# A change to a kernel

A Trainium2 kernel in raw Bass. Each change is traced through the code before it is run; then its result is given, and at the end why.

## The inputs

From the reference program:

~~~python
kernel_name = 'mk_seq_postln_d2_jaxref_r8_3ea232'
~~~

The reference program's inputs, by name, type and shape:

~~~text
L0_attn_x: float32 [4, 512, 256]
L0_attn_wq: float32 [256, 256]
L0_attn_wk: float32 [256, 64]
L0_attn_wv: float32 [256, 64]
L0_attn_wo: float32 [256, 256]
L0_attn_sink: float32 [1, 16, 1, 1]
L0_ffn_w_gate: int8 [256, 1024]
L0_ffn_w_up: int8 [256, 1024]
L0_ffn_w_down: int8 [1024, 256]
L0_ffn_s_gate: float32 [1024]
L0_ffn_s_up: float32 [1024]
L0_ffn_s_down: float32 [256]
L1_attn_w_qkv: float32 [768, 256]
L1_attn_b_qkv: float32 [768]
L1_attn_w_out: float32 [256, 256]
L1_attn_b_out: float32 [256]
L1_ffn_gate_w: float32 [16, 256]
L1_ffn_w1: bfloat16 [16, 176, 256]
L1_ffn_w2: bfloat16 [16, 256, 176]
L1_ffn_w3: bfloat16 [16, 176, 256]
L1_ffn_sw1: bfloat16 [352, 256]
L1_ffn_sw2: bfloat16 [256, 352]
L1_ffn_sw3: bfloat16 [352, 256]
~~~

## The kernel

This version passes the check below. Parts that the changes do not touch are left out, as marked.

~~~python
import numpy as np
import concourse.bass as bass
from concourse import mybir
from contextlib import ExitStack
F32, F32R, BF16 = mybir.dt.float32, mybir.dt.float32r, mybir.dt.bfloat16
I8, I32, U32 = mybir.dt.int8, mybir.dt.int32, mybir.dt.uint32
ALU = mybir.AluOpType
ACT = mybir.ActivationFunctionType
AX = mybir.AxisListType
P = 128
B, T, C = 4, 512, 256
NT, KC = T // P, C // P
H, HD = 16, 16
KVH0 = 4
HALF_WINDOW = 64
NG, GH = 4, 4
NQKV = (C + 2 * KVH0 * HD, 3 * C)
QKH = (H + KVH0, 2 * H)
INTER = 1024
NI = INTER // P
E, I = 16, 176
SHARED = 2
# ... lines 23 to 28 stand in the diff
SCALE = HD ** -0.5
MASKED = -1e30
STACK = 64
SHIFT = 3 * HD
PAIRS = H // 2
# ... lines 34 to 47 left out
    return [(q0, middle, q0 + HALF_WINDOW - kt * P, 1), (middle, q0 + n, 0, -1)]
PARTS = ([[(0, 0), (1, 192)], [(2, 0), (3, 256)]],
# ... lines 50 to 56 stand in the diff
MAX_HEADS = tuple([min(GH, 512 // query_tile_keys(l, t)[1]) for t in range(NT)] for l in (0, 1))
MAX_ITEMS = tuple([(t, j) for t in range(NT) for j in range(GH // MAX_HEADS[l][t])] for l in (0, 1))
# ... lines 59 to 61 left out
    def __init__(self, sem, per, primed=0, before=0):
        self.sem, self.per, self.primed, self.before = sem, per, primed, before
# ... lines 64 to 79 left out
def rotary_tables():
    half = HD // 2
    inv = (np.float32(1.0) / np.float32(10000.0) ** (np.arange(half, dtype=np.float32) / np.float32(half))).astype(np.float32)
    f = np.arange(T, dtype=np.float32)[:, None] * inv[None, :]
    c, s = np.cos(f).astype(np.float32), np.sin(f).astype(np.float32)
# ... lines 85 to 91 stand in the diff
    def sb(name, shape, dt=F32):
        return scope[-1].enter_context(nc.sbuf_tensor(name, shape, dt))
    def signal(name, per, primed=0):
        return Signal(ctx.enter_context(nc.semaphore(name)), per, primed)
# ... lines 96 to 103 stand in the diff
        ident_r = sb("ident_r", [P, P], F32R)
        ident_b = sb("ident_b", [P, P], BF16)
        band = sb("band", [P, 256], BF16)
        causal_q = sb("causal_q", [P, P], BF16)
        rot = sb("rot", [P, NT, 2, HD])
        carry = sb("carry", [P, 8])
        carry_p = sb("carry_p", [P, 2 * NG * 3])
        idle_b = sb("idle_b", [P, 512], BF16)
# ... lines 112 to 127 stand in the diff
        y_tmp = sb("y_tmp", [P, 2, C])
        gw_raw = sb("gw_raw", [P, KC, E])
# ... lines 130 to 141 left out
        su_sb = sb("su_sb", [P, NI])
        sd_sb = sb("sd_sb", [P, C])
# ... lines 144 to 150 stand in the diff
        wqkv_s, wo_s = [wqkv0_s, wqkv1_s], [wo0_s, wo1_s]
        attn_scope = ExitStack()
        scope.append(attn_scope)
        prob = sb("prob", [P, PROB_BUFS, GH, 512])
# ... lines 155 to 159 left out
        shift_row = sb("shift_row", [GH, 2, T], F32R)
# ... lines 161 to 181 left out
        w13_sb = sb("w13_sb", [P, NE, KC, 2 * I], F32R)
# ... lines 183 to 185 left out
        idxf = sb("idxf", [P, TT, 2])
        tsum = sb("tsum", [P, TT])
        topw_all = sb("topw_all", [P, TT, 2])
        slot_f = sb("slot_f", [P, TT, 2])
        slot = sb("slot", [P, TT, 2], U32)
        w2_sb = sb("w2_sb", [IH, NE, 2, C], F32R)
        y_all = sb("y_all", [P, TT, C])
# ... lines 193 to 200 left out
        pos_hot = sb("pos_hot", [P, TT, 2, E])
        past = sb("past", [P, NS, E])
# ... lines 203 to 215 stand in the diff
        scope.pop()
        phase2.close()
        def tile_of(buffer, width, l, t):
# ... lines 219 to 225 stand in the diff
            return tile_of(rot_s, QKH[l] * HD, l, t)
        HEAD_STEPS = NT + 2
        N1 = len(PARTS[1])
        HEAD_SLOT = NG + 2 - HEAD_STEPS // N1
        assert HEAD_STEPS % N1 == 0 and HEAD_SLOT >= NG
        w_in = [signal(f"w_in{i}", 0) for i in range(4)]
        consts_in = signal("consts_in", 0)
# ... lines 233 to 237 left out
        x0_in = signal("x0_in", 16)
# ... lines 239 to 247 left out
        sh_tr, sh_out = (staged(n, NG, NG) for n in ("sh_tr", "sh_out"))
        sh_row = [staged(f"sh_row{g}", 2 * 16, 2 * 16) for g in range(NG)]
        scored, exped = (staged(n, *[NG * GH * len(PARTS[l]) for l in (0, 1)]) for n in ("scored", "exped"))
# ... lines 251 to 262 left out
        zero_x = signal("zero_x", 0)
# ... lines 264 to 268 left out
        slotted, owned = signal("slotted", 0), signal("owned", 0)
        scattered = signal("scattered", 0)
        U = SHARED * TT
        xg_tr, xg_hi, xg_lo, sh_up, sh_silu, sh_h, sh_htr, sh_hhi, sh_hlo, sh_down, sh_y = (signal(n, 0) for n in (
            "xg_tr", "xg_hi", "xg_lo", "sh_up", "sh_silu", "sh_h", "sh_htr", "sh_hhi", "sh_hlo", "sh_down", "sh_y"))
        xs_in = [signal(f"xs_in{r}", 0) for r in range(4)]
# ... lines 275 to 283 stand in the diff
            raw = (wqkv0, wo0, wqkv1, wo1)
# ... lines 285 to 291 stand in the diff
                        sp.wait_ge(*sh_out[l].at(b, g + 1))
                        for parity in (0, 1):
                            sp.dma_start(qT[STACK * parity + SHIFT:STACK * parity + SHIFT + 1, 2 * g:2 * g + 2, :].bitcast(F32),
# ... lines 295 to 307 stand in the diff
                load(q, q)
            for m in range((NS - 4) // 4):
                for r in range(4):
# ... lines 311 to 316 stand in the diff
            sp.wait_ge(y_out.sem, 16 * B)
        @block.gpsimd
        def _(pool):
            n_made = [0]
            def then(ins):
# ... lines 322 to 327 stand in the diff
            pool.dma_start(wg_sb[:], w_gate.bitcast(I8).rearrange("(k p) n -> p k n", p=P)).then_inc(w_int8.sem, 16)
            pool.dma_start(wu_sb[:], w_up.bitcast(I8).rearrange("(k p) n -> p k n", p=P)).then_inc(w_int8.sem, 16)
            pool.dma_start(wd_sb[:], w_down.bitcast(I8).rearrange("(k p) n -> p k n", p=P)).then_inc(w_int8.sem, 16)
            then(pool.tensor_copy(ident_r[:], ident[:]))
            then(pool.memset(ident_b[:], 0.0))
            then(pool.affine_select(out=ident_b[:], in_=ident_b[:], compare_op=ALU.not_equal, fill=1.0, base=0,
                                    pattern=[[-1, P]], channel_multiplier=1))
            then(pool.memset(band[:], 0.0))
            then(pool.affine_select(out=band[:], in_=band[:], compare_op=ALU.is_ge, fill=MASKED, base=0,
                                    pattern=[[1, 256]], channel_multiplier=-1))
            then(pool.affine_select(out=band[:], in_=band[:], compare_op=ALU.is_ge, fill=MASKED, base=2 * HALF_WINDOW,
                                    pattern=[[-1, 256]], channel_multiplier=1))
            then(pool.memset(causal_q[:], 0.0))
            then(pool.affine_select(out=causal_q[:], in_=causal_q[:], compare_op=ALU.is_ge, fill=MASKED, base=0,
                                    pattern=[[-1, P]], channel_multiplier=1))
# ... lines 343 to 346 left out
            then(pool.memset(ones_b[:], 1.0))
            then(pool.memset(tri[:], 0.0))
            then(pool.affine_select(out=tri[:], in_=tri[:], compare_op=ALU.is_ge, fill=1.0, base=0,
                                    pattern=[[-1, P]], channel_multiplier=1))
            then(pool.iota(iota_s[:], pattern=[[P, NS]], base=0, channel_multiplier=0,
# ... lines 352 to 362 stand in the diff
            assert n_made[0] == MADE
            def project_rest(b, l, t):
                nh, kvh = QKH[l], (KVH0, H)[l]
# ... lines 366 to 369 left out
                pool.tensor_tensor(out=rot_c[:, 0:nh * HD].rearrange("p (h d) -> p h d", d=HD),
                                   in0=qkv_tile(l, t)[:, 0:nh * HD].rearrange("p (h d) -> p h d", d=HD),
                                   in1=cos, op=ALU.mult).then_inc(cosd[l].sem, 1)
# ... lines 373 to 378 left out
            def batch(b, last):
# ... lines 380 to 384 left out
                for l in (0, 1):
                    if l == 1:
                        for t in range(NT):
                            project_rest(b, 1, t)
                        if last:
                            pool.dma_start(w13_sb[:, E:NE, :, :], w13[:, E:NE, :, :]).then_inc(shared_in.sem, 16)
# ... lines 391 to 397 left out
                    for g in range(NG):
                        for p, part in enumerate(PARTS[l]):
                            buf = (g * len(PARTS[l]) + p) % PROB_BUFS
                            pool.wait_ge(*exped[l].at(b, (g * len(PARTS[l]) + p + 1) * GH))
                            c = (l * NG + g) * 3 + p
                            pool.tensor_tensor(out=carry_p[:, c:c + 1], in0=neg_half[:], in1=neg_half[:], op=ALU.add)
                            for kt, col in part:
                                q0, n = key_tile_queries(l, kt)
                                for lo_q, hi_q, base, sign in unseen(l, kt):
                                    sel = prob[:, buf, :, col + lo_q - q0:col + hi_q - q0]
                                    ins = pool.affine_select(out=sel, in_=sel, compare_op=ALU.is_ge, fill=0.0, base=base,
                                                             pattern=[[0, GH], [sign, hi_q - lo_q]], channel_multiplier=-sign)
# ... lines 410 to 412 left out
                    if l == 1 and last:
                        pool.wait_ge(*scored[1].at(b, NG * GH * len(PARTS[1])))
# ... lines 415 to 418 left out
                    if l == 0:
                        for m in range(NI):
                            pool.wait_ge(*f_hi.at(b, m + 1))
                            pool.tensor_tensor(out=fT[:, 1, m, :], in0=fuse_sb[:, m % 2, :],
                                               in1=fT[:, 0, m, :].bitcast(F32), op=ALU.subtract).then_inc(f_lo.sem, 1)
                        rstd_of(1)
            for k in range(HEAD_STEPS):
                head_step(0, k)
            for b in range(B - 1):
                batch(b, False)
# ... lines 429 to 468 stand in the diff
            act.dma_start(bqkv_sb[:], b_qkv.partition_broadcast(P)).then_inc(consts_in.sem, 16)
            act.dma_start(bout_sb[:], b_out.partition_broadcast(P)).then_inc(consts_in.sem, 16)
            act.dma_start(gw_raw[:], gate_w.rearrange("(k p) e -> p k e", p=P)).then_inc(gw_in.sem, 16)
            dst = (wqkv_s[0], wo_s[0], wqkv_s[1], wo_s[1])
            def load_table(i, func):
                act.activation(table_out[:, i:i + 1], table_in[:], func)
            def weights_hi(i):
                act.wait_ge(w_in[i].sem, 16)
                act.activation(dst[i][:, 0, :, :], w_raw[i][:], ACT.Copy).then_inc(w_hi.sem, 1)
# ... lines 478 to 485 stand in the diff
                act.activation(xT[:, 0, :, t * P:(t + 1) * P],
                               ps[:, bank0 + t % 2, 0:C].rearrange("p (k q) -> p k q", k=KC),
                               ACT.Copy).then_inc(hi[n].sem, 1)
            def logits_out(turn):
                act.wait_ge(*logits.at(turn, 1))
                act.activation(logit_all[:, turn * NT:(turn + 1) * NT, :], ps[:, 0, 0:NT * E].rearrange("p (t e) -> p t e", e=E), ACT.Copy).then_inc(logit_kept.sem, 1)
            def head_step(b, k):
                if k < NT:
                    split_hi(b, "x0", k, bank0=0)
                if 1 <= k <= NT:
                    act.wait_ge(*qkv[0].at(b, k))
                    act.activation(qkv_tile(0, k - 1), ps[:, 2, 0:NQKV[0]], ACT.Copy).then_inc(qkv_out[0].sem, 1)
            def stack(b, l, t):
                act.wait_ge(*roped[l].at(b, t + 1))
# ... lines 500 to 506 stand in the diff
                nk = QKH[l] - H
                k = rot_tile(l, t)[:, C:C + nk * HD].rearrange("p (h d) -> p h d", d=HD)
                if l == 1:
                    kd = k_st[:, :, 0:4 * HD].rearrange("p h (r d) -> p h r d", r=2)[:, :, :, 0:HD]
                    act.activation(kd, k.unsqueeze(2).to_broadcast([P, H, 2, HD]), ACT.Copy).then_inc(st_hi[l].sem, 1)
                else:
# ... lines 513 to 515 left out
                    act.activation(kk[:, :, :, 2 * HD:3 * HD], kb, ACT.Copy).then_inc(st_hi[l].sem, 1)
                if t >= 1:
                    stack_out(b, l, t - 1)
            def stack_out(b, l, t):
                act.wait_ge(*q_tr[l].at(b, t + 1))
                act.activation(qT[:, :, t * P:(t + 1) * P], ps[:, 2:4, :].rearrange("p a (n q) -> p (a n) q", q=P),
                               ACT.Copy).then_inc(q_out[l].sem, 1)
                n_blk = (KVH0, PAIRS)[l]
                act.wait_ge(*k_tr[l].at(b, t + 1))
                act.activation(kT[STACK:P, 1:2 * n_blk:2, t * P:(t + 1) * P],
                               ps[STACK:P, K_BANK[l]:K_BANK[l] + 2, :].rearrange("p a (n q) -> p (a n) q", q=P)[:, 0:n_blk, :],
                               ACT.Copy).then_inc(k_odd[l].sem, 1)
            def batch(b, last):
                def attention(l):
# ... lines 530 to 535 left out
                        stack_out(b, 1, NT - 1)
                    def shift_out(g):
# ... lines 538 to 548 stand in the diff
                            act.wait_ge(*o_tr[l].at(b, g))
                        act.activation(oT[:], ps[:, 6, :], ACT.Copy).then_inc(oT_out[l].sem, 1)
                    for s in range(NG + 2):
# ... lines 552 to 561 left out
                        for p in range(n_parts):
                            n = PART_COLS[l][p]
                            part = g * n_parts + p
                            if part >= PROB_BUFS:
                                act.wait_ge(*pv[l].at(b, part - PROB_BUFS + 1))
# ... lines 567 to 579 stand in the diff
                                    oT_copy(g - 1)
                            if l == 1 and s >= HEAD_SLOT and not last:
                                head_step(b + 1, (s - HEAD_SLOT) * N1 + p)
                    if l == 0:
                        load_table(0, ACT.Silu)
# ... lines 585 to 590 left out
                for m in range(NI):
# ... lines 592 to 594 left out
                    act.activation(gate_sb[:, m % 2, :], ps[:, m % 2, :], ACT.Silu,
                                   scale=sg_sb[:, m:m + 1]).then_inc(silued.sem, 1)
                    if m >= 1:
                        act.wait_ge(*fused.at(b, m))
                        act.activation(fT[:, 0, m - 1, :], fuse_sb[:, (m - 1) % 2, :], ACT.Copy).then_inc(f_hi.sem, 1)
                act.wait_ge(*fused.at(b, NI))
                act.activation(fT[:, 0, NI - 1, :], fuse_sb[:, (NI - 1) % 2, :], ACT.Copy).then_inc(f_hi.sem, 1)
# ... lines 602 to 617 left out
            act.activation(gw_s[:, 0, :, :], gw_raw[:], ACT.Copy).then_inc(gw_split.sem, 1)
# ... lines 619 to 624 left out
            act.wait_ge(*logit_kept.at(B - 1, 1))
            act.activation(score[:], logit_all[:], ACT.Exp, scale=-1.0).then_inc(exp_l.sem, 1)
            load_table(2, ACT.Silu)
            def shared_in_hi(t):
                act.wait_ge(xg_tr.sem, t + 1)
                act.activation(xgT[:, 0, :, t % 4 * P:(t % 4 + 1) * P],
                               ps[:, (2, 7)[t % 2], 0:C].rearrange("p (k q) -> p k q", k=KC), ACT.Copy).then_inc(xg_hi.sem, 1)
            shared_in_hi(0)
            shared_in_hi(1)
            for u in range(U + 1):
                if u % 2 == 0 and u // 2 + 2 < TT:
                    shared_in_hi(u // 2 + 2)
                if u < U:
                    act.wait_ge(sh_up.sem, u + 1)
                    act.activation(act_a[:, u % 2, :], ps[:, u % 2, 0:I], ACT.Silu).then_inc(sh_silu.sem, 1)
                if u >= 1:
                    act.wait_ge(sh_htr.sem, u)
# ... lines 642 to 647 stand in the diff
                    act.activation(xsT[:, r % 2, 0, :, :], ps[:, 3 + r % 2, 0:C].rearrange("p (k n) -> p k n", k=KC),
                                   ACT.Copy).then_inc(xs_hi.sem, 1)
# ... lines 650 to 652 left out
                if on(2):
                    act.wait_ge(e_htr.sem, q - 1)
# ... lines 655 to 673 stand in the diff
                                  in0=ps[:, bank0 + t % 2, 0:C].rearrange("p (k q) -> p k q", k=KC),
                                  in1=xT[:, 0, :, t * P:(t + 1) * P].bitcast(F32),
                                  op=ALU.subtract).then_inc(lo[n].sem, 1)
            def rope(b, l, t):
# ... lines 678 to 691 left out
                dve.tensor_tensor(out=rot_tile(l, t), in0=rot_tile(l, t), in1=rot_c[:, 0:nh * HD],
                                  op=ALU.add).then_inc(roped[l].sem, 1)
            def stack(b, l, t):
                nk = QKH[l] - H
# ... lines 696 to 702 stand in the diff
                if l == 1:
                    dve.tensor_tensor(out=k_st[:, :, HD:2 * HD], in0=k, in1=k_st[:, :, 0:HD].bitcast(F32),
                                      op=ALU.subtract).then_inc(st_lo[l].sem, 1)
                else:
                    kk = k_st[:, 0:2 * KVH0, :].rearrange("p (h r) s -> p h r s", r=2)
                    dve.tensor_tensor(out=kk[:, :, :, HD:2 * HD], in0=k.unsqueeze(2).to_broadcast([P, KVH0, 2, HD]),
                                      in1=kk[:, :, :, 0:HD].bitcast(F32), op=ALU.subtract).then_inc(st_lo[l].sem, 1)
# ... lines 710 to 722 left out
            def batch(b, last):
                steps = [0]
                def then(ins, carrier=False):
                    steps[0] += 1
                    ins.then_inc(dve_step.sem, 1)
                    dve.wait_ge(*dve_step.at(b, steps[0]))
                    if carrier:
                        dve.memset(carry[:, 0:1], 0.0)
# ... lines 731 to 760 left out
                def attention(l):
# ... lines 762 to 790 left out
                    for s in range(NG + 2):
                        if s < NG:
                            for i, (t, j) in enumerate(MAX_ITEMS[l]):
# ... lines 794 to 797 left out
                                dve.tensor_reduce(out=negmax[:, t, s * GH + j * mh:s * GH + (j + 1) * mh],
                                                  in_=ps[:, k % 3, 0:mh * n].rearrange("p (h n) -> p h n", n=n),
                                                  axis=AX.X, op=ALU.max, negate=True).then_inc(maxed[l].sem, 1)
# ... lines 801 to 861 left out
            for s in (0, 1):
                ins = dve.tensor_tensor(out=hot_all[:, :, s, :], in0=iota_e[:].unsqueeze(1).to_broadcast([P, TT, E]),
# ... lines 864 to 866 left out
            dve.tensor_tensor(out=chosen[:], in0=hot_all[:, :, 0, :], in1=hot_all[:, :, 1, :], op=ALU.add).then_inc(counted.sem, 1)
# ... lines 868 to 877 left out
            after(dve.tensor_tensor(out=tile_inc[:], in0=tile_inc[:], in1=room[:].unsqueeze(2).to_broadcast([P, E, TT]), op=ALU.add))
            after(dve.tensor_tensor(out=pos[:], in0=ps[:, 5, 0:TT * E].rearrange("p (t e) -> p t e", e=E),
                                    in1=tile_inc[:].rearrange("p e t -> p t e"), op=ALU.add))
            for s in (0, 1):
                ins = dve.tensor_tensor(out=pos_hot[:, :, s, :], in0=pos[:], in1=hot_all[:, :, s, :], op=ALU.mult)
# ... lines 883 to 888 stand in the diff
            after(dve.tensor_reduce(out=owner_f[:], in_=past[:], axis=AX.X, op=ALU.add))
            dve.tensor_scalar(out=owner[:], in0=owner_f[:], scalar1=float(E - 1), scalar2=None, op0=ALU.min).then_inc(owned.sem, 1)
            def shared_in_lo(t):
                dve.wait_ge(xg_hi.sem, t + 1)
                dve.tensor_tensor(out=xgT[:, 1, :, t % 4 * P:(t % 4 + 1) * P],
                                  in0=ps[:, (2, 7)[t % 2], 0:C].rearrange("p (k q) -> p k q", k=KC),
                                  in1=xgT[:, 0, :, t % 4 * P:(t % 4 + 1) * P].bitcast(F32),
                                  op=ALU.subtract).then_inc(xg_lo.sem, 1)
            shared_in_lo(0)
            shared_in_lo(1)
            for u in range(U + 2):
                if u % 2 == 0 and u // 2 + 2 < TT:
                    shared_in_lo(u // 2 + 2)
                if u < U:
                    dve.wait_ge(sh_silu.sem, u + 1)
                    dve.tensor_tensor(out=h_sb[:, u % 2, :], in0=ps[:, u % 2, I:2 * I], in1=act_a[:, u % 2, :],
                                      op=ALU.mult).then_inc(sh_h.sem, 1)
                if 1 <= u <= U:
                    dve.wait_ge(sh_hhi.sem, u)
                    dve.tensor_tensor(out=hT[:, (u - 1) % 2, 1, :, :],
                                      in0=ps[0:IH, 3 + (u - 1) % 2, 0:2 * P].rearrange("p (k q) -> p k q", k=2),
                                      in1=hT[:, (u - 1) % 2, 0, :, :].bitcast(F32), op=ALU.subtract).then_inc(sh_hlo.sem, 1)
# ... lines 911 to 923 stand in the diff
                                      op=ALU.mult).then_inc(e_h.sem, 1)
                if on(2):
                    dve.wait_ge(e_hhi.sem, q - 1)
                    dve.tensor_tensor(out=hT[:, (r - 2) % 2, 1, :, :], in0=ps[0:IH, 5 + (r - 2) % 2, 0:2 * P].rearrange("p (k n) -> p k n", k=2),
                                      in1=hT[:, (r - 2) % 2, 0, :, :].bitcast(F32), op=ALU.subtract).then_inc(e_hlo.sem, 1)
                if on(3):
                    dve.wait_ge(e_down.sem, q - 2)
                    if not (isinstance(q, int) and q - 3 < 4):
                        dve.wait_ge(ys_kept[(r - 3) % 4].sem, before(3) * 16)
                    dve.tensor_copy(ys_sb[:, (r - 3) % 4, :], ps[:, (2, 7)[(r - 3) % 2], 0:C]).then_inc(e_y.sem, 1)
            run_steps(dve, vector_step)
            n_y = [0]
            def y_then(ins):
# ... lines 937 to 960 stand in the diff
            pe.wait_ge(w_lo.sem, 1)
# ... lines 962 to 996 left out
            def stack_tr(b, l, t):
# ... lines 998 to 1001 left out
                elif l == 0:
# ... lines 1003 to 1009 stand in the diff
                if t >= 1:
# ... lines 1011 to 1264 left out
            def tensor_step(q, r, on, before):
# ... lines 1266 to 1290 left out
                if on(3):
                    e = expert_of(q, 3)
                    pe.wait_ge(e_hlo.sem, q - 2)
                    if not (first and q < 5):
                        pe.wait_ge(e_y.sem, q - 4)
                    for part in (0, 1):
                        for k in (0, 1):
                            ins = pe.matmul(ps[:, (2, 7)[(r - 3) % 2], 0:C], hT[:, (r - 3) % 2, part, k, :], w2_sb[:, bass.ds(e, 1), k, :],
                                            start=(part + k == 0), stop=(part + k == 2))
                    ins.then_inc(e_down.sem, 1)
                steps_done.append(q)
            pe.wait_ge(owned.sem, 1)
            pe.wait_ge(w13_in.sem, 16 * E // 4)
# ... lines 1304 to 1318 stand in the diff
        "wo1": g["L1_attn_w_out"].T, "b_out": g["L1_attn_b_out"], "gate_w": g["L1_ffn_gate_w"].T,
        "rotary": rotary_tables(),
    }
    w1 = np.concatenate([g["L1_ffn_w1"], g["L1_ffn_sw1"].reshape(SHARED, I, C)])
    w3 = np.concatenate([g["L1_ffn_w3"], g["L1_ffn_sw3"].reshape(SHARED, I, C)])
# ... lines 1324 to 1338 left out
~~~

## The check

Each version is built for the chip and then run in the instruction-level simulator with its race detector on. The run must end, and the outputs must be finite and agree with the reference within bounds. A version can fail by a data race, a semaphore race, a deadlock, NaN or inf, wrong values, a read of memory that it has not written, or a refusal by the build. The simulator fills memory that was never written with NaN and refuses most reads of bytes that still belong to an earlier tile.

## Change 1, to the kernel above

~~~diff
--- before.py
+++ after.py
@@ -23,6 +23,7 @@
 NE = E + SHARED
 IH = I // 2
 TOK = B * T
+CX = C + 2
 TT = B * NT
 NS = (2 * TOK + E * (P - 1)) // P
 EPS = 1e-5
@@ -50,7 +51,6 @@
          [[(0, 0)], [(1, 0), (3, 384)], [(2, 0)]])
 PART_COLS = tuple([sum(key_tile_queries(l, kt)[1] for kt, _ in part) for part in PARTS[l]] for l in (0, 1))
 PROB_BUFS = 3
-BACK_BUFS = 6
 IDLE_HEAD, IDLE_TAIL, IDLE_FFN = 10, 4, 4
 PV_LAG = 6
 SHIFT_AT = 2
@@ -85,7 +85,7 @@
     cos = np.stack([c, c], -1).reshape(T, HD)
     sin = np.stack([-s, s], -1).reshape(T, HD)
     return np.ascontiguousarray(np.concatenate([cos, sin], 1))
-def build(nc, x, wqkv0, wo0, sink, sink_jg, w_gate, w_up, w_down, s_gate, s_up, s_down,
+def build(nc, x, wqkv0, wo0, sink, w_gate, w_up, w_down, s_gate, s_up, s_down,
           wqkv1, b_qkv, wo1, b_out, gate_w, w13, w2, rotary, out):
     ctx = ExitStack()
     scope = [ctx]
@@ -96,8 +96,8 @@
     def staged(name, *raises):
         sem = ctx.enter_context(nc.semaphore(name))
         return [Signal(sem, sum(raises), 0, sum(raises[:i])) for i in range(len(raises))]
-    xs_dram = nc.dram_tensor("slot_x", (NS * P, C), F32, kind="Internal").ap()
-    ys_dram = nc.dram_tensor("slot_y", (NS * P, C), F32, kind="Internal").ap()
+    xs_dram = nc.dram_tensor("slot_x", (NS * P, CX), F32, kind="Internal").ap()
+    ys_dram = nc.dram_tensor("token_y", (2 * TOK + 2 * P, C), F32, kind="Internal").ap()
     with ctx:
         ps = ctx.enter_context(nc.psum_tensor("ps", [P, 8, 512], F32))
         ident = sb("ident", [P, P])
@@ -112,16 +112,15 @@
         table_in, table_out = sb("table_in", [P, 1]), sb("table_out", [P, 4])
         neg_half = sb("neg_half", [P, 1])
         sink4 = sb("sink4", [P, H])
-        neg_sink = sb("neg_sink", [GH, NG])
         iota_e = sb("iota_e", [P, E])
-        zeros = sb("zeros", [P, C])
+        empty = sb("empty", [P, CX])
         tri = sb("tri", [P, P], BF16)
         ones_b = sb("ones_b", [P, P], BF16)
         scan_keep = sb("scan_keep", [P, E, TT])
         ones_e = sb("ones_e", [P, E])
         iota_s = sb("iota_s", [P, NS])
         logit_all = sb("logit_all", [P, TT, E])
-        x_all = sb("x_all", [P, TT, C])
+        x_all = sb("x_all", [P, TT, CX])
         wo1_s = sb("wo1_s", [P, 2, KC, C], F32R)
         bout_sb = sb("bout_sb", [P, C])
         xT = sb("xT", [P, 2, KC, T], F32R)
@@ -144,7 +143,7 @@
         v_aug0 = sb("v_aug0", [P, NT, KVH0, 32])
         wqkv1_s = sb("wqkv1_s", [P, 2, KC, NQKV[1]], F32R)
         bqkv_sb = sb("bqkv_sb", [P, 3 * C])
-        q_st = sb("q_st", [P, H, STACK], F32R)
+        q_st = [sb(f"q_st{l}", [P, H, STACK], F32R) for l in (0, 1)]
         kT = sb("kT", [P, H, T], F32R)
         k_st = sb("k_st", [P, H, STACK], F32R)
         v_aug = [v_aug0, sb("v_aug1", [P, NT, H, 32])]
@@ -203,13 +202,15 @@
         owner_f = sb("owner_f", [P, NS])
         owner = sb("owner", [P, NS], I32)
         xgT = sb("xgT", [P, 2, KC, T], F32R)
-        xs_sb = sb("xs_sb", [P, 4, C])
+        xs_sb = sb("xs_sb", [P, 4, CX])
         xsT = sb("xsT", [P, 2, 2, KC, P], F32R)
         act_a = sb("act_a", [P, 2, I])
         h_sb = sb("h_sb", [P, 2, I])
         hT = sb("hT", [IH, 2, 2, 2, P], F32R)
         ys_sb = sb("ys_sb", [P, 4, C])
-        back = sb("back", [P, BACK_BUFS, 2, C])
+        diag_w = sb("diag_w", [P, TT, 2, P])
+        y_row = sb("y_row", [P, 8], U32)
+        shift2 = sb("shift2", [P, TT])
         mv2 = sb("mv2", [P, TT, 2])
         stats2 = sb("stats2", [P, TT, 6])
         rstd2 = sb("rstd2", [P, TT])
@@ -219,7 +220,7 @@
             o = (t if l == 0 else t % 2) * width
             return buffer[:, o:o + width]
         def x_tile(b, t):
-            return x_all[:, b * NT + t, :]
+            return x_all[:, b * NT + t, 0:C]
         def qkv_tile(l, t):
             return tile_of(qkv_sb, NQKV[l], l, t)
         def rot_tile(l, t):
@@ -275,9 +276,14 @@
         ys_kept = [signal(f"ys_kept{r}", 0) for r in range(4)]
         xs_tr, xs_hi, xs_lo, e_up, e_silu, e_h, e_htr, e_hhi, e_hlo, e_down, e_y = (
             signal(n, 0) for n in ("xs_tr", "xs_hi", "xs_lo", "e_up", "e_silu", "e_h", "e_htr", "e_hhi", "e_hlo", "e_down", "e_y"))
-        back_in = [signal(f"back_in{r}", 0) for r in range(BACK_BUFS)]
+        dst_put = signal("dst_put", 0)
+        diag_put = signal("diag_put", 0)
+        back_in = [signal(f"back_in{g}", 0) for g in range(B)]
         y_step = signal("y_step", 0)
-        y_var, y_rstd, y_norm, y_out = (signal(n, 0) for n in ("y_var", "y_rstd", "y_norm", "y_out"))
+        y_sum, y_var, y_rstd, y_shift, y_norm, y_out = (signal(n, 0) for n in ("y_sum", "y_var", "y_rstd", "y_shift", "y_norm", "y_out"))
+        empty_in = signal("empty_in", 0)
+        tok_in = signal("tok_in", 0)
+        back = w13_sb[:].rearrange("p e k n -> p (e k n)")[:, 0:TT * 2 * C].bitcast(F32).rearrange("p (t k c) -> p t k c", t=TT, k=2)
         block = ctx.enter_context(nc.Block())
         @block.sync
         def _(sp):
@@ -285,7 +291,7 @@
             for i in range(4):
                 sp.dma_start(w_raw[i][:], raw[i].rearrange("(k p) n -> p k n", p=P)).then_inc(w_in[i].sem, 16)
             x_tiles = x.rearrange("b (t p) c -> b p t c", p=P)
-            sp.dma_start(x_all[:, 0:NT, :], x_tiles[0]).then_inc(x0_in.sem, 16)
+            sp.dma_start(x_all[:, 0:NT, 0:C], x_tiles[0]).then_inc(x0_in.sem, 16)
             def batch(b, last):
                 for l in (0, 1):
                     for g in range(NG):
@@ -295,13 +301,14 @@
                                          shift_row[parity:GH:2, g % 2, :].bitcast(F32)).then_inc(sh_row[g][l].sem, 16)
                     if l == 0 and not last:
                         sp.wait_ge(*x0_in.at(b, 16))
-                        sp.dma_start(x_all[:, (b + 1) * NT:(b + 2) * NT, :], x_tiles[b + 1]).then_inc(x0_in.sem, 16)
+                        sp.dma_start(x_all[:, (b + 1) * NT:(b + 2) * NT, 0:C], x_tiles[b + 1]).then_inc(x0_in.sem, 16)
             for b in range(B - 1):
                 batch(b, False)
             batch(B - 1, True)
             def load(q, r):
                 if not (isinstance(q, int) and q < 4):
                     sp.wait_ge(xs_tr.sem, q - 3)
+                    sp.wait_ge(dst_put.sem, q - 3)
                 sp.dma_start(xs_sb[:, r, :], xs_dram.rearrange("(s p) c -> s p c", p=P)[q]).then_inc(xs_in[r].sem, 16)
             sp.wait_ge(scattered.sem, 16 * 2 * TT)
             for q in range(4):
@@ -311,6 +318,11 @@
                     load(m * 4 + (4 + r), r)
             for q in range(4 + (NS - 4) // 4 * 4, NS):
                 load(q, q % 4)
+            y_rows = ys_dram[0:2 * TOK, :].rearrange("(t p k) c -> p t k c", p=P, k=2)
+            for r in range(4):
+                sp.wait_ge(ys_kept[r].sem, 16 * len(range(r, NS, 4)))
+            for g in range(0, B, 2):
+                sp.dma_start(back[:, g * NT:(g + 1) * NT, :, :], y_rows[:, g * NT:(g + 1) * NT, :, :]).then_inc(back_in[g].sem, 16)
             for g in range(B):
                 sp.wait_ge(y_norm.sem, (g + 1) * NT)
                 sp.dma_start(out[g].rearrange("(t p) c -> p t c", p=P), y_all[:, g * NT:(g + 1) * NT, :]).then_inc(y_out.sem, 16)
@@ -322,6 +334,11 @@
                 n_made[0] += 1
                 ins.then_inc(made.sem, 1)
                 pool.wait_ge(made.sem, n_made[0])
+            pool.wait_ge(start_dve.sem, 1)
+            pool.iota(empty[:, C:C + 1], pattern=[[0, 1]], base=2 * TOK, channel_multiplier=2,
+                      allow_small_or_imprecise_dtypes=True).then_inc(empty_in.sem, 1)
+            pool.iota(x_all[:, :, C], pattern=[[2 * P, TT]], base=0, channel_multiplier=2,
+                      allow_small_or_imprecise_dtypes=True).then_inc(tok_in.sem, 1)
             then(pool.memset(ident[:], 0.0))
             then(pool.affine_select(out=ident[:], in_=ident[:], compare_op=ALU.not_equal, fill=1.0, base=0,
                                     pattern=[[-1, P]], channel_multiplier=1))
@@ -352,11 +369,14 @@
                            allow_small_or_imprecise_dtypes=True))
             then(pool.iota(iota_e[:], pattern=[[1, E]], base=0, channel_multiplier=0,
                            allow_small_or_imprecise_dtypes=True))
-            pool.wait_ge(consts_in.sem, 8 * 16)
-            then(pool.tensor_scalar(out=neg_sink[:], in0=neg_sink[:], scalar1=-1.0 / SCALE, scalar2=None, op0=ALU.mult))
-            then(pool.memset(q_st[:].bitcast(F32), 0.0))
+            pool.wait_ge(consts_in.sem, 7 * 16)
+            then(pool.tensor_scalar(out=sink4[:], in0=sink4[:], scalar1=1.0 / SCALE, scalar2=None, op0=ALU.mult))
+            for l in (0, 1):
+                then(pool.memset(q_st[l][:].bitcast(F32), 0.0))
+            then(pool.tensor_copy(q_st[0][:, :, SHIFT + 1], sink4[:]))
+            then(pool.tensor_tensor(out=q_st[0][:, :, SHIFT + 2], in0=sink4[:], in1=q_st[0][:, :, SHIFT + 1].bitcast(F32), op=ALU.subtract))
             then(pool.memset(k_st[:].bitcast(F32), 0.0))
-            then(pool.memset(k_st[:, :, SHIFT:SHIFT + 1].bitcast(F32), 1.0))
+            then(pool.memset(k_st[:, :, SHIFT:SHIFT + 3].bitcast(F32), 1.0))
             for l in (0, 1):
                 then(pool.memset(v_aug[l][:], 0.0))
                 then(pool.memset(v_aug[l][:, :, :, HD:HD + 1], 1.0))
@@ -429,40 +449,28 @@
             batch(B - 1, True)
             pool.wait_ge(zero_x.sem, 16)
             pool.wait_ge(slotted.sem, 1)
+            pool.wait_ge(tok_in.sem, 1)
             for t in range(TT):
                 for k in (0, 1):
                     pool.indirect_dma_start(out=xs_dram, out_offset=bass.IndirectOffsetOnAxis(ap=slot[:, t, k:k + 1], axis=0),
                                             in_=x_all[:, t, :], in_offset=None).then_inc(scattered.sem, 16)
             def store(q, r):
                 pool.wait_ge(e_y.sem, q + 1)
-                pool.dma_start(ys_dram.rearrange("(s p) c -> s p c", p=P)[q], ys_sb[:, r, :]).then_inc(ys_kept[r].sem, 16)
+                pool.indirect_dma_start(out=ys_dram, out_offset=bass.IndirectOffsetOnAxis(ap=y_row[:, q % 8:q % 8 + 1], axis=0),
+                                        in_=ys_sb[:, r, :], in_offset=None).then_inc(ys_kept[r].sem, 16)
             for q in range(3):
                 store(q, q)
             for m in range((NS - 3) // 4):
                 for i in range(4):
                     store(m * 4 + (3 + i), (3 + i) % 4)
-            for r in range(4):
-                pool.wait_ge(ys_kept[r].sem, 16 * len(range(r, NS, 4)))
-            def rstd_of_pair(t):
+            for t in range(0, TT, 2):
                 pool.wait_ge(y_var.sem, t + 2)
                 pool.tensor_tensor(out=rstd2[:, t:t + 2], in0=mv2[:, t:t + 2, 1], in1=neg_half[:].to_broadcast([P, 2]),
                                    op=ALU.pow).then_inc(y_rstd.sem, 1)
-            for t in range(TT):
-                if t >= BACK_BUFS:
-                    pool.wait_ge(y_var.sem, t - BACK_BUFS + 1)
-                for k in (0, 1):
-                    pool.indirect_dma_start(out=back[:, t % BACK_BUFS, k, :], out_offset=None, in_=ys_dram,
-                                            in_offset=bass.IndirectOffsetOnAxis(ap=slot[:, t, k:k + 1], axis=0)
-                                            ).then_inc(back_in[t % BACK_BUFS].sem, 16)
-                if t >= 4 and t % 2 == 0:
-                    rstd_of_pair(t - 4)
-            rstd_of_pair(TT - 4)
-            rstd_of_pair(TT - 2)
         @block.scalar
         def _(act):
             act.dma_start(rot[:], rotary.rearrange("(t p) (a d) -> p t a d", p=P, a=2)).then_inc(consts_in.sem, 16)
             act.dma_start(sink4[:], sink.partition_broadcast(P)).then_inc(consts_in.sem, 16)
-            act.dma_start(neg_sink[:], sink_jg).then_inc(consts_in.sem, 16)
             act.dma_start(sg_sb[:], s_gate).then_inc(consts_in.sem, 16)
             act.dma_start(su_sb[:], s_up).then_inc(consts_in.sem, 16)
             act.dma_start(sd_sb[:], s_down.partition_broadcast(P)).then_inc(consts_in.sem, 16)
@@ -478,8 +486,8 @@
             act.wait_ge(start_dve.sem, 1)
             load_table(3, ACT.Exp)
             weights_hi(0)
-            act.wait_ge(start_dve.sem, 1)
-            act.dma_start(xs_dram.rearrange("(s p) c -> p s c", p=P), zeros[:].unsqueeze(1).to_broadcast([P, NS, C])
+            act.wait_ge(empty_in.sem, 1)
+            act.dma_start(xs_dram.rearrange("(s p) c -> p s c", p=P), empty[:].unsqueeze(1).to_broadcast([P, NS, CX])
                           ).then_inc(zero_x.sem, 16)
             def split_hi(b, n, t, bank0=6):
                 act.wait_ge(*tr[n].at(b, t + 1))
@@ -500,7 +508,7 @@
                 if t >= 1:
                     act.wait_ge(*q_tr[l].at(b, t))
                 q = rot_tile(l, t)[:, 0:C].rearrange("p (h d) -> p h d", d=HD)
-                act.activation(q_st[:, :, 0:2 * HD].rearrange("p h (r d) -> p h r d", r=2),
+                act.activation(q_st[l][:, :, 0:2 * HD].rearrange("p h (r d) -> p h r d", r=2),
                                q.unsqueeze(2).to_broadcast([P, H, 2, HD]), ACT.Copy).then_inc(st_hi[l].sem, 1)
                 if t >= 1:
                     act.wait_ge(*k_tr[l].at(b, t))
@@ -538,11 +546,7 @@
                         act.wait_ge(*sh_tr[l].at(b, g + 1))
                         if g >= 2:
                             act.wait_ge(*sh_row[g - 2][l].at(b, 2 * 16))
-                        if l == 0:
-                            act.activation(shift_row[:, g % 2, :], ps[0:GH, 7, :], ACT.Identity,
-                                           bias=neg_sink[:, g:g + 1]).then_inc(sh_out[l].sem, 1)
-                        else:
-                            act.activation(shift_row[:, g % 2, :], ps[0:GH, 7, :], ACT.Copy).then_inc(sh_out[l].sem, 1)
+                        act.activation(shift_row[:, g % 2, :], ps[0:GH, 7, :], ACT.Copy).then_inc(sh_out[l].sem, 1)
                     def oT_copy(g):
                         act.wait_ge(*pv[l].at(b, (g + 1) * n_parts))
                         if g >= 1:
@@ -567,13 +571,8 @@
                             for j in range(GH):
                                 i = part * GH + j
                                 act.wait_ge(*scored[l].at(b, i + 1))
-                                if l == 0:
-                                    h = g * GH + j
-                                    act.activation(prob[:, part % PROB_BUFS, j, 0:n], ps[:, 3 + i % 3, 0:n], ACT.Exp,
-                                                   bias=sink4[:, h:h + 1], scale=SCALE).then_inc(exped[l].sem, 1)
-                                else:
-                                    act.activation(prob[:, part % PROB_BUFS, j, 0:n], ps[:, 3 + i % 3, 0:n], ACT.Exp,
-                                                   scale=SCALE).then_inc(exped[l].sem, 1)
+                                act.activation(prob[:, part % PROB_BUFS, j, 0:n], ps[:, 3 + i % 3, 0:n], ACT.Exp,
+                                               scale=SCALE).then_inc(exped[l].sem, 1)
                                 if p == 0 and j == SHIFT_AT - 1 and s <= NG:
                                     shift_out(s - 1)
                                 if p == 1 and j == 1 and g >= 1:
@@ -642,6 +641,11 @@
                     act.activation(hT[:, (u - 1) % 2, 0, :, :],
                                    ps[0:IH, 3 + (u - 1) % 2, 0:2 * P].rearrange("p (k q) -> p k q", k=2),
                                    ACT.Copy).then_inc(sh_hhi.sem, 1)
+                if u < U:
+                    if u == 0:
+                        act.wait_ge(slotted.sem, 1)
+                    act.activation(diag_w[:, u // 2, u % 2, :], ident[:], ACT.Copy,
+                                   scale=topw_all[:, u // 2, u % 2:u % 2 + 1]).then_inc(diag_put.sem, 1)
             def scalar_step(q, r, on, before):
                 if on(0):
                     act.wait_ge(xs_tr.sem, q + 1)
@@ -655,19 +659,29 @@
                     act.activation(hT[:, (r - 2) % 2, 0, :, :], ps[0:IH, 5 + (r - 2) % 2, 0:2 * P].rearrange("p (k n) -> p k n", k=2),
                                    ACT.Copy).then_inc(e_hhi.sem, 1)
             run_steps(act, scalar_step)
+            y_rows = ys_dram[0:2 * TOK, :].rearrange("(t p k) c -> p t k c", p=P, k=2)
+            for r in range(4):
+                act.wait_ge(ys_kept[r].sem, 16 * len(range(r, NS, 4)))
+            for g in range(1, B, 2):
+                act.dma_start(back[:, g * NT:(g + 1) * NT, :, :], y_rows[:, g * NT:(g + 1) * NT, :, :]).then_inc(back_in[g].sem, 16)
+            load_table(3, ACT.Identity)
+            for t in range(TT):
+                act.wait_ge(y_shift.sem, t // 2 + 1)
+                act.activation(y_all[:, t, :], ps[:, t % 8, 0:C], ACT.Identity, bias=shift2[:, t:t + 1],
+                               scale=rstd2[:, t:t + 1]).then_inc(y_norm.sem, 1)
         @block.vector
         def _(dve):
             dst = (wqkv_s[0], wo_s[0], wqkv_s[1], wo_s[1])
             dve.memset(table_in[:], 0.0)
             dve.memset(idle_b[:], 0.0)
-            dve.memset(zeros[:], 0.0).then_inc(start_dve.sem, 1)
+            dve.memset(empty[:], 0.0).then_inc(start_dve.sem, 1)
             dve.memset(kT[:].bitcast(F32), 0.0).then_inc(start_dve.sem, 1)
             def weights_lo(i):
                 dve.wait_ge(w_hi.sem, i + 1)
                 dve.tensor_tensor(out=dst[i][:, 1, :, :], in0=w_raw[i][:], in1=dst[i][:, 0, :, :].bitcast(F32),
                                   op=ALU.subtract).then_inc(w_lo.sem, 1)
             weights_lo(0)
-            dve.wait_ge(consts_in.sem, 8 * 16)
+            dve.wait_ge(consts_in.sem, 7 * 16)
             def split_lo(b, n, t, bank0=6):
                 dve.wait_ge(*hi[n].at(b, t + 1))
                 dve.tensor_tensor(out=xT[:, 1, :, t * P:(t + 1) * P],
@@ -696,7 +710,7 @@
                 dve.wait_ge(*roped[l].at(b, t + 1))
                 dve.wait_ge(*st_hi[l].at(b, 2 * t + 1))
                 q = rot_tile(l, t)[:, 0:C].rearrange("p (h d) -> p h d", d=HD)
-                dve.tensor_tensor(out=q_st[:, :, 2 * HD:3 * HD], in0=q, in1=q_st[:, :, 0:HD].bitcast(F32),
+                dve.tensor_tensor(out=q_st[l][:, :, 2 * HD:3 * HD], in0=q, in1=q_st[l][:, :, 0:HD].bitcast(F32),
                                   op=ALU.subtract).then_inc(st_lo[l].sem, 1)
                 dve.wait_ge(*st_hi[l].at(b, 2 * t + 2))
                 k = rot_tile(l, t)[:, C:C + nk * HD].rearrange("p (h d) -> p h d", d=HD)
@@ -883,6 +897,7 @@
                 if s:
                     after(ins)
             after(dve.tensor_reduce(out=slot_f[:], in_=pos_hot[:], axis=AX.X, op=ALU.add))
+            dve.tensor_copy(x_all[:, :, C + 1], idxf[:, :, 0])
             dve.tensor_copy(slot[:], slot_f[:]).then_inc(slotted.sem, 1)
             after(dve.tensor_tensor(out=past[:], in0=iota_s[:].unsqueeze(2).to_broadcast([P, NS, E]),
                                     in1=room_inc[:].unsqueeze(1).to_broadcast([P, NS, E]), op=ALU.is_ge))
@@ -911,13 +926,15 @@
                 if u >= 3 and u % 2 == 1:
                     t = (u - 3) // 2
                     dve.wait_ge(sh_down.sem, t + 1)
-                    dve.tensor_tensor(out=y_all[:, t, :], in0=ps[:, 5 + t % 2, 0:C], in1=x_all[:, t, :],
+                    dve.tensor_tensor(out=y_all[:, t, :], in0=ps[:, 5 + t % 2, 0:C], in1=x_all[:, t, 0:C],
                                       op=ALU.add).then_inc(sh_y.sem, 1)
             def vector_step(q, r, on, before):
                 if on(0):
                     dve.wait_ge(xs_hi.sem, q + 1)
                     dve.tensor_tensor(out=xsT[:, r % 2, 1, :, :], in0=ps[:, 3 + r % 2, 0:C].rearrange("p (k n) -> p k n", k=KC),
                                       in1=xsT[:, r % 2, 0, :, :].bitcast(F32), op=ALU.subtract).then_inc(xs_lo.sem, 1)
+                    dve.scalar_tensor_tensor(out=y_row[:, q % 8:q % 8 + 1], in0=xs_sb[:, r, C + 1:C + 2], scalar=owner_f[:, q:q + 1],
+                                             in1=xs_sb[:, r, C:C + 1], op0=ALU.not_equal, op1=ALU.add).then_inc(dst_put.sem, 1)
                 if on(1):
                     dve.wait_ge(e_silu.sem, q)
                     dve.tensor_tensor(out=h_sb[:, (r - 1) % 2, :], in0=ps[:, (r - 1) % 2, I:2 * I], in1=act_a[:, (r - 1) % 2, :],
@@ -937,24 +954,16 @@
                 n_y[0] += 1
                 ins.then_inc(y_step.sem, 1)
                 dve.wait_ge(y_step.sem, n_y[0])
-            def finish(t):
-                dve.wait_ge(y_rstd.sem, t // 2 + 1)
-                dve.tensor_scalar(out=y_all[:, t, :], in0=y_all[:, t, :], scalar1=mv2[:, t, 0:1], scalar2=rstd2[:, t:t + 1],
-                                  op0=ALU.subtract, op1=ALU.mult).then_inc(y_norm.sem, 1)
             for t in range(TT):
-                dve.wait_ge(back_in[t % BACK_BUFS].sem, 32 * (t // BACK_BUFS + 1))
-                for k in (0, 1):
-                    y_then(dve.scalar_tensor_tensor(out=y_all[:, t, :], in0=back[:, t % BACK_BUFS, k, :], scalar=topw_all[:, t, k:k + 1],
-                                                    in1=y_all[:, t, :], op0=ALU.mult, op1=ALU.add))
-                y_then(dve.bn_stats(out=stats2[:, t, :], in_=y_all[:, t, :]))
+                dve.wait_ge(y_sum.sem, t + 1)
+                y_then(dve.bn_stats(out=stats2[:, t, :], in_=ps[:, t % 8, 0:C]))
                 y_then(dve.bn_aggr(out=mv2[:, t, :], in_=stats2[:, t, :]))
                 dve.tensor_scalar(out=mv2[:, t, 1:2], in0=mv2[:, t, 1:2], scalar1=EPS, scalar2=None,
                                   op0=ALU.add).then_inc(y_var.sem, 1)
-                if t >= 5 and t % 2:
-                    finish(t - 5)
-                    finish(t - 4)
-            for t in range(TT - 4, TT):
-                finish(t)
+                for pair in ([t // 2 - 1] if t % 2 and t >= 3 else []) + ([t // 2] if t == TT - 1 else []):
+                    dve.wait_ge(y_rstd.sem, pair + 1)
+                    dve.scalar_tensor_tensor(out=shift2[:, 2 * pair:2 * pair + 2], in0=mv2[:, 2 * pair:2 * pair + 2, 0], scalar=-1.0,
+                                             in1=rstd2[:, 2 * pair:2 * pair + 2], op0=ALU.mult, op1=ALU.mult).then_inc(y_shift.sem, 1)
         @block.tensor
         def _(pe):
             pe.wait_ge(made.sem, 2)
@@ -1003,7 +1012,7 @@
                     pe.wait_ge(*qkv_out[0].at(b, NT))
                 for n in range(PAIRS):
                     ins = pe.matmul(ps[:, 2 + n // 4, (n % 4) * P:(n % 4 + 1) * P],
-                                    q_st[:, 2 * n:2 * n + 2, :].rearrange("p h s -> p (h s)"), ident_r[:],
+                                    q_st[l][:, 2 * n:2 * n + 2, :].rearrange("p h s -> p (h s)"), ident_r[:],
                                     start=True, stop=True)
                 ins.then_inc(q_tr[l].sem, 1)
                 pe.wait_ge(*st_lo[l].at(b, 2 * t + 2))
@@ -1304,15 +1313,25 @@
             pe.wait_ge(w2_in.sem, 16 * E // 4)
             pe.wait_ge(sh_y.sem, TT)
             run_steps(pe, tensor_step)
-MADE = 27
-_INPUTS = ("x", "wqkv0", "wo0", "sink", "sink_jg", "w_gate", "w_up", "w_down", "s_gate", "s_up", "s_down",
+            pe.wait_ge(diag_put.sem, 2 * TT)
+            pe.wait_ge(e_y.sem, NS)
+            for t in range(TT):
+                if t >= 8:
+                    pe.wait_ge(y_norm.sem, t - 7)
+                pe.matmul(ps[:, t % 8, 0:C], ident[:], y_all[:, t, :], start=True, stop=False)
+                if t % NT == 0:
+                    pe.wait_ge(back_in[t // NT].sem, 16)
+                pe.matmul(ps[:, t % 8, 0:C], diag_w[:, t, 0, :], back[:, t, 0, :], start=False, stop=False)
+                pe.matmul(ps[:, t % 8, 0:C], diag_w[:, t, 1, :], back[:, t, 1, :], start=False, stop=True).then_inc(y_sum.sem, 1)
+MADE = 30
+_INPUTS = ("x", "wqkv0", "wo0", "sink", "w_gate", "w_up", "w_down", "s_gate", "s_up", "s_down",
            "wqkv1", "b_qkv", "wo1", "b_out", "gate_w", "w13", "w2", "rotary")
 def lay_out(inputs):
     g = {n: np.asarray(v) for n, v in inputs.items()}
     a = {
         "x": g["L0_attn_x"],
         "wqkv0": np.concatenate([g["L0_attn_wq"], g["L0_attn_wk"], g["L0_attn_wv"]], 1),
-        "wo0": g["L0_attn_wo"], "sink": g["L0_attn_sink"].reshape(H), "sink_jg": g["L0_attn_sink"].reshape(NG, GH).T,
+        "wo0": g["L0_attn_wo"], "sink": g["L0_attn_sink"].reshape(H),
         "w_gate": np.ascontiguousarray(g["L0_ffn_w_gate"]).view(np.int32), "w_up": np.ascontiguousarray(g["L0_ffn_w_up"]).view(np.int32), "w_down": np.ascontiguousarray(g["L0_ffn_w_down"]).view(np.int32),
         "s_gate": g["L0_ffn_s_gate"].reshape(NI, P).T, "s_up": g["L0_ffn_s_up"].reshape(NI, P).T, "s_down": g["L0_ffn_s_down"],
         "wqkv1": g["L1_attn_w_qkv"].T, "b_qkv": g["L1_attn_b_qkv"],
~~~

### Trace

1. Hunks in order.
- CX = 258; BACK_BUFS goes; `sink_jg` leaves the arguments.
- `slot_x` rows grow to CX; `token_y` has 2*2048+256 = 4352 rows.
- `neg_sink` goes; `zeros` becomes `empty` [P,CX]; `x_all` rows become 258; `q_st` becomes one buffer per layer.
- `xs_sb` is widened; new `diag_w`, `y_row`, `shift2`; `back` becomes a view of `w13_sb`.
- New semaphores dst_put, diag_put, y_sum, y_shift, empty_in, tok_in; back_in goes from 6 to 4.
- SP: x loads narrowed, `load` waits dst_put, two block loads of y rows. Pool: two iotas, sink setup, indirect stores, simpler rstd loop.
- ACT: sink bias gone, diag_w writes, two loads, final normalisation from PSUM. DVE: x_all column C+1, y_row, statistics from PSUM, shift2. PE: three matmuls per tile over banks t % 8. MADE = 30.

2. Counts. The consts_in DMAs on ACT are rot, sink4, sg, su, sd, bqkv, bout: seven, matching `7 * 16` in both waits. Pool `then` calls: the scale of neg_sink is replaced by one of sink4 (0), a second q_st memset (+1), copy and subtract (+2). 27+3 = 30. The two iotas carry their own semaphores and do not count.

3. Is `empty` complete before it is broadcast? DVE memsets it and raises start_dve; Pool waits 1, then writes column C with 4096+2p and raises empty_in; ACT waits empty_in before its DMA. Column C+1 remains 0. No part is unwritten.

4. `x_all` columns. C gets 256t+2p = 2*token, which is below 4096 and exact. The x DMAs write only 0:C, so bytes are disjoint. C+1 is written by `dve.tensor_copy(x_all[:, :, C + 1], idxf[:, :, 0])`, with no increment, just before the copy raising slotted. Pool waits slotted and tok_in. The Trainium skill's VectorE page describes a drain; it warns about a following reader on DVE without a wait. Here the next DVE operation does not read that column, and the reader waits on a later DVE completion. idxf was already consumed in hot_all. Covered.

5. Routing arithmetic. `y_row` = (C+1 != owner_f[q]) + column C. A real slot of the first choice gives 2*token, of the second 2*token+1; two choices name distinct experts, so all 4096 rows are written once. owner_f counts experts whose end is at or below the slot, so it is the true owner for used slots. Empty slots give 4096+2p or +1, at most 4351, inside 4352. The loaded view `(t p k)` gives row 256t+2p+k, the same mapping.

6. Do unordered stores hit the same rows? NS = (4096+2032)//128 = 47. Empty slots of different tiles share the rows 4096+2p+1, and store q and q+1 are not ordered with each other: Pool waits only e_y. That is a physical write-write overlap, though x = 0 there, so every such row is written with zero, and these rows are never read. Within one DMA p differs, so indices are unique. Whether the detector resolves dynamic rows is not visible; 32 unordered indirect writes to `slot_x` stand on this queue in the same form, to disjoint rows. This stays an open risk.

7. y_row slot reuse. Step q writes q % 8 while store q-8 may read it. In step q-1, on(3) handles tile q-4 and waits ys_kept for store q-8. For q = 8: step 7 treats tile 4 and waits store 0. Exact fit. Store q itself waits e_y q+1, raised by DVE after the y_row write of q. If `r` in run_steps is q modulo 4 (left out), `xs_sb[:, r, ...]` matches load.

8. xs_sb reuse: load(4) waits xs_tr 1 and dst_put 1, so both PE and DVE have finished tile 0. load(46) waits 43, tile 42, same slot 2. DVE reads after xs_hi, which implies xs_tr and the load. Closed for all readers shown.

9. `back` over w13_sb: 16*2*256 = 8192 of 18*704 = 12672 words. Both load issuers wait all four ys_kept totals (12,12,12,11), which imply every e_y and hence every expert matmul; the shared experts came earlier. back_in[0..3] each receive one DMA, value 16; PE waits at t = 0,4,8,12. SP issues g=0,2; ACT g=1,3.

10. PE tail. It waits e_y 47, so banks of the expert phase are drained, and sh_y TT covers y_all. diag_put reaches 32 = 2*TT. Tile t uses bank t % 8 with start only on the first matmul. For t=8 it waits y_norm 1, for t=15 y_norm 8: the same bank's ACT read is finished, and the DVE bn_stats precedes it. Operands are all F32, output 256 columns within a bank.

11. Could the tail lock up? DVE finishes pair 0 at t=3 after Pool's y_rstd 1 (y_var 2). t=15 handles pairs 6 and 7, totalling 8. Tile 7's y_norm needs pair 3, done at DVE t=9, while PE t=9 needs only y_norm 2. ACT waits t//2+1 up to 8. It advances. ACT overwrites y_all[t] only after y_sum through bn_stats and y_shift, so after the PE read. ACT and DVE never read one bank together for the same reason.

12. Normalisation: shift2 = -mean*rstd; bn_aggr is waited through y_then, rstd through y_rstd. Identity with scale and bias gives (y-mean)*rstd.

13. diag_w: ACT waits slotted at u=0; DVE raises it before the shared loop, no cycle. `ACT.Copy` with a [P,1] scale is accepted in the form of a scale pointer. The line that writes topw_all is left out; it belongs to routing before slotted as far as names show.

14. Sink. q_st[0] columns 49 and 50 hold hi and lo of sink/SCALE, k_st columns 48:51 hold 1. ACT and DVE write only 0:48, so constants survive. Score gains sink/SCALE for every key of a head. Previously shift carried -sink/SCALE and exp carried +sink, cancelling. Now, if the max matmul spans these rows, the shift takes the sink in and it cancels; if not, a uniform factor e^sink cancels in numerator over denominator. That matmul is left out. Layer 1 has zeros there. Row 48 is zero until the shift DMA, as before.

15. Space: `phase2` gains 16384-12288 plus small items, near 4.1 KiB; attention gains 4 KiB for the second q_st. The total cannot be formed. Semaphores net +4.

16. Weighing: no certain fault is found. Leading risks are the shared trash rows of step 6, then space. The riskiest new access, `back` over `w13_sb`, is closed by the four `ys_kept` waits. The forecast is that it passes.

Verdict before the run: it passes the check (chance of passing: 77 in 100).

### Result

The version failed with a data race.

~~~text
RaceCondition: Single-core race (core 0)
WRITE(token_y) without proper synchronization with prior op WRITE(token_y) that updates ys_kept0 to 32, but this WRITE only waited on ys_kept0 >= 16. Both are SDMA packets (numbered per (queue, engine) ring, over the whole run, in the order their producers registered them): prior is packet #49 on SWDGE queue 0 (qPoolDynamic) engine 8; current is packet #51 on SWDGE queue 0 (qPoolDynamic) engine 8: same ring (engine 8), but no packet from #49 up to (not including) #51 carries DMB or WB, and a bit on the later packet itself orders nothing before it. Remedy: DMB or WB on the earlier packet (or on [cut]
Prior Instruction I-1182 :  PL DMACopy out=[dt.float32@token_y_set:[[256, 4352], [1, 256]]] in=[dt.float32@ys_sb_set:[[1024, 128], [1, 256]], dt.uint32@y_row_set+4:[[8, 128], [1, 1]], R[Pool_last_index_1180]] queue=qPoolDynamic mode=Copy oob_is_err=True cce_op=AluOpType.bypass single_packet=False ant_dge_precooked=False  update:S[ys_kept0]+=16
Current Instruction I-1190 :  PL DMACopy out=[dt.float32@token_y_set:[[256, 4352], [1, 256]]] in=[dt.float32@ys_sb_set+512:[[1024, 128], [1, 256]], dt.uint32@y_row_set+6:[[8, 128], [1, 1]], R[Pool_last_index_1188]] queue=qPoolDynamic mode=Copy oob_is_err=True cce_op=AluOpType.bypass single_packet=False ant_dge_precooked=False  update:S[ys_kept2]+=16
~~~

## Trying a fix

Step 6 of the trace names this fault: in the message, cut at its end, `ys_kept0` to 32 is store 4, and `y_row` column 6 is store 6. Stores must complete one by one: a single wait supplies this, whereas separate rows need another fill layout.

~~~diff
--- before.py
+++ after.py
@@ -457,4 +457,6 @@
             def store(q, r):
                 pool.wait_ge(e_y.sem, q + 1)
+                if q:
+                    pool.wait_ge(ys_kept[(q - 1) % 4].sem, 16 * ((q - 1) // 4 + 1))
                 pool.indirect_dma_start(out=ys_dram, out_offset=bass.IndirectOffsetOnAxis(ap=y_row[:, q % 8:q % 8 + 1], axis=0),
                                         in_=ys_sb[:, r, :], in_offset=None).then_inc(ys_kept[r].sem, 16)
~~~

Store q now starts after store q-1 has posted its full 16, so by induction after every earlier store; the shared rows 4096 to 4351 have ordered writes. Store 6 waits `ys_kept[1]` at 32, which store 5 supplies, and the next increment of that semaphore comes later on Pool, so no count races. A store waits only for older work, so no cycle arises. The risk left is the tail, which this failure may have hidden: `back`, the PSUM sums, the final normalisation. Chance of passing: 81 in 100.

The patched version passed the check.

The run confirms that ordering the stores removes the race; the patched version was not run on a chip. The patch cures the fault but adds more order than needed. "Stores must complete one by one" is too strong: two stores to disjoint rows need no order. It gives up their overlap. The other place is the fill: the iota of `empty`, the broadcast DMA that copies it to every tile, and the size of `ys_dram`, changed so that each tile gets its own empty rows.

## Why change 1 failed

Within one ring a later write is not ordered after an earlier write without a barrier bit, as the message states, and nothing is ordered across engines. The Trainium skill's DMA page gives the remedy: wait for the first DMA's completion semaphore. Before the change each q wrote its own block of `slot_y`, so open stores could not overlap. The message prints no row; real rows are distinct by step 5, though part of the routing is left out, so the rows that two stores share are empty ones. The scatters to `slot_x` stay unordered in the patched version, which passed, so the check does tell rows apart.

On a chip the write order is really open, yet both stores carry zeros computed from zero inputs, and `y_rows` reads only `ys_dram[0:2 * TOK, :]`. By the code only the checker objects (not run).

The trace in hindsight. Step 6 found the fault and let it go. It leaned on "every such row is written with zero, and these rows are never read". That bears on the values, but the check fails on two unordered writes to one location whatever they hold.

Its second support, the 32 scatters to `slot_x` that are also unordered, was no comparison: those rows are disjoint, as the step itself says. The single `pattern=[[0, 1]]` column, broadcast over NS, gives the empty slots of all tiles whose `owner_f` is not 0 the same rows, and DVE's wait on `ys_kept[(r - 3) % 4]` leaves up to three earlier stores open (`run_steps` and `before` are left out; the message's `ys_kept0 >= 16` agrees). Both lines are printed, so the overlap could be called likely before a run; the patched version closes it with one more wait.

Step 16 then wrote "no certain fault is found" and ranked this overlap as a mere risk. Step 5 had shown rows within bounds and real rows unique; step 6 then found the empty ones shared, which was enough to forecast a failure. Steps 5 and 7 hold on recount.

To carry over. When plain block stores become indirect stores, check that padding rows too have distinct destinations across all DMAs in flight, or that a completion wait orders the stores that share them. Identical or never-read data does not excuse unordered writes under a race check.
